# A change to a kernel

A Trainium2 kernel in raw Bass. Each change is traced through the code before it is run; then its result is given, and at the end why.

## The inputs

From the reference program:

~~~python
kernel_name = 'mk_perceiver_d1_seqx_r2_a6c956'
~~~

The reference program's inputs, by name, type and shape:

~~~text
x: float32 [8, 64, 512]
ctx_1024: float32 [8, 1601, 512]
L0_xattn_Wq: float32 [512, 512]
L0_xattn_bq: float32 [512]
L0_xattn_Wk: float32 [512, 512]
L0_xattn_bk: float32 [512]
L0_xattn_Wv: float32 [512, 512]
L0_xattn_bv: float32 [512]
L0_xattn_ln_gamma: float32 [512]
L0_xattn_ln_beta: float32 [512]
L0_attn_q_weight: float32 [512, 16, 32]
L0_attn_v_weight: float32 [512, 16, 32]
L0_attn_out_w: float32 [512, 512]
L0_attn_out_b: float32 [512]
L0_ffn_w_q: float32 [512, 512]
L0_ffn_w_k: float32 [512, 512]
L0_ffn_w_gate: float32 [512, 64]
L0_ffn_value_experts: float32 [8, 8, 512, 64]
L0_ffn_output_experts: float32 [8, 8, 64, 512]
~~~

## The kernel

This version passes the check below. Parts that the changes do not touch are left out, as marked.

~~~python
from contextlib import ExitStack
from math import sqrt
import concourse.bass as bass
from concourse import mybir
F32 = mybir.dt.float32
F32R = mybir.dt.float32r
BF16 = mybir.dt.bfloat16
ALU = mybir.AluOpType
ACT = mybir.ActivationFunctionType
AX_X = mybir.AxisListType.X
P = 128
MASKED = -1e30
LN_EPS = 1e-5
def perceiver_block(nc, a, out):
    B, S, D = a["x"].shape
    T = a["ctx_1024"].shape[1]
    N = B * S
    KC = D // P
    NT = N // P
# ... lines 20 to 24 left out
    D1 = D // H1
    H2 = 8
    D2 = D // H2
    NE = 8
    NG = S // 16
    INV1 = 1.0 / sqrt(D1)
# ... lines 31 to 33 left out
    assert (N, D, KC, NT, CH, NG) == (512, 512, 4, 4, 3, 4) and 0 < REM < P
    with ExitStack() as ctx:
        def sb(name, shape, dt=F32):
            return ctx.enter_context(nc.sbuf_tensor(name, shape, dt))
        def sem(name):
            return ctx.enter_context(nc.semaphore(name))
        raw = sb("raw", [P, NSLOT, D])
        hi = sb("hi", [P, NSLOT, D], F32R)
        lo = sb("lo", [P, NSLOT, D], F32R)
        xres = sb("xres", [P, NT, D])
        xn = sb("xn", [P, NT, D])
        qT = sb("qT", [P, KC, N])
        g32 = sb("g32", [P, KC, D])
        mb = sb("mb", [P, KC, D])
        wk = sb("wk", [P, KC, D])
        kv = sb("kv", [P, B, D])
        sx = sb("sx", [P, B, D])
        wvh = sb("wvh", [P, KC, D], F32R)
        wvl = sb("wvl", [P, KC, D], F32R)
        gh = sb("gh", [P, KC, D], F32R)
        gl = sb("gl", [P, KC, D], F32R)
        par = sb("par", [P, 3, D])
        psum_tmp = sb("psum_tmp", [P, D])
# ... lines 57 to 64 left out
        neghalf = sb("neghalf", [P, S])
        cb = sb("cb", [P, KC, P])
        scol = sb("scol", [P, KC, 4 * B])
        halves = sb("halves", [P, 48])
        hm4 = sb("hm4", [64, 4])
# ... lines 70 to 75 stand in the diff
        vareps = sb("vareps", [P, NT])
        rstd = sb("rstd", [P, NT])
        negmax = sb("negmax", [P, 2, H2])
        rz = sb("rz", [P, 2, H2])
        esum = sb("esum", [P, 2, H2])
# ... lines 81 to 84 left out
        left, right, srow = raw[0:64, 12, :], raw[0:64, 11, :], raw[:, 10, :]
# ... lines 86 to 94 left out
        vv = sxf[:, 0:NG * H1 * (D1 + 1)].rearrange("p (g h d) -> p g h d", g=NG, h=H1)
        vals = sxf[:, 0:NT * D].rearrange("p (i h e) -> p i h e", i=NT, h=H2)
        gmT = sxf[0:H2 * NE, 3136:3136 + N]
        oT = xn
        gate_rep = [wk, g32]
        o_buf = [mb, qT]
        gm_rows = nc.dram_tensor("gm_rows", [H2 * NE, N], F32).ap()
        ering = sxf[:, 2112:2112 + 2 * D].rearrange("p (r n) -> p r n", r=2)
# ... lines 103 to 109 left out
        ps = ctx.enter_context(nc.psum_tensor("ps", [P, 8, 512], F32))
        acc, mir = ps[:, 0:3, :], ps[:, 3:6, :]
        bank = [ps[:, n, :] for n in range(8)]
        ld_x, ld_qv, ld_wq, ld_wv, ld_wk, ld_par = (sem(s) for s in ("ld_x", "ld_qv", "ld_wq", "ld_wv", "ld_wk", "ld_par"))
        ld_ctx = [sem(f"ld_ctx{c}") for c in range(CH + 1)]
        ld_first, ld_second = sem("ld_first"), sem("ld_second")
# ... lines 116 to 122 stand in the diff
        xT_mm, xT_hi, xT_lo = sem("xT_mm"), sem("xT_hi"), sem("xT_lo")
        w_hi, w_lo = sem("w_hi"), sem("w_lo")
        q_mm, q_done = sem("q_mm"), sem("q_done")
        ctx_hi, ctx_lo, ctx_sum, sum_out = (sem(s) for s in ("ctx_hi", "ctx_lo", "ctx_sum", "sum_out"))
        gram_mm, cr_act, cr_dve, g_up, mir_mm, g_add, gt_mm, gh_done, gl_done = (
            sem(s) for s in ("gram_mm", "cr_act", "cr_dve", "g_up", "mir_mm", "g_add", "gt_mm", "gh_done", "gl_done"))
        m_mm, m_done, kv_mm, kv_done = (sem(s) for s in ("m_mm", "m_done", "kv_mm", "kv_done"))
        half_ones, s_mm, srow_done, sT_mm, s_done, r_mm, pick_done = (
            sem(s) for s in ("half_ones", "s_mm", "srow_done", "sT_mm", "s_done", "r_mm", "pick_done"))
        bk_near, rk_near, rv_sum, right_near, rb_done, r2_mm, r2_dve, r2_act = (
            sem(s) for s in ("bk_near", "rk_near", "rv_sum", "right_near", "rb_done", "r2_mm", "r2_dve", "r2_act"))
        att_mm, y_done, xb_done, z_done, x1_done, ob_done = (
            sem(s) for s in ("att_mm", "y_done", "xb_done", "z_done", "x1_done", "ob_done"))
        qq_done, vv_mm, vv_done, samepos_done = (sem(s) for s in ("qq_done", "vv_mm", "vv_done", "samepos_done"))
        d_mm, d_add, d_exp, sqb_mm, row_done, d_rec, nv_mm, nv_done, vv_ones = (
            sem(s) for s in ("d_mm", "d_add", "d_exp", "sqb_mm", "row_done", "d_rec", "nv_mm", "nv_done", "vv_ones"))
        lg_mm, mx_done, nm_done, e_done, eT_mm, eT_done = (
            sem(s) for s in ("lg_mm", "mx_done", "nm_done", "e_done", "eT_mm", "eT_done"))
        pT_mm, pT_hi, pT_lo, op_mm, x2_done = (sem(s) for s in ("pT_mm", "pT_hi", "pT_lo", "op_mm", "x2_done"))
        k_done, wg_hi_done, wg_lo_done, gl_mm, gT_done, gl2_mm, ge_done, g_step, gm_done = (
            sem(s) for s in ("k_done", "wg_hi_done", "wg_lo_done", "gl_mm", "gT_done", "gl2_mm", "ge_done", "g_step", "gm_done"))
        gmT_mm, gmT_done, gm_stored = (sem(s) for s in ("gmT_mm", "gmT_done", "gm_stored"))
        ld_rep = [sem("ld_rep0"), sem("ld_rep1")]
        v_zero, v_mm, v_gated, v_added = (sem(s) for s in ("v_zero", "v_mm", "v_gated", "v_added"))
        e_rec, e_scaled, num_mm, oT_done = (sem(s) for s in ("e_rec", "e_scaled", "num_mm", "oT_done"))
        o_mul, o_hi, o_lo, out_mm, fin, st_out = (sem(s) for s in ("o_mul", "o_hi", "o_lo", "out_mm", "fin", "st_out"))
# ... lines 149 to 153 left out
        def half(h):
            return slice(4 * h, 4 * h + 4)
        def parts(e):
            return NT * (e + 1) if e < 2 else 2 * NT + e - 1
        def of_tile(i):
            return slice(i * P, (i + 1) * P)
# ... lines 160 to 164 left out
        def chunk(c):
            return (slice(ROWS * c, ROWS * c + ROWS), P) if c < CH else (slice(CH * ROWS, CH * ROWS + 1), REM)
# ... lines 167 to 186 left out
        def head_block(t, c, j):
            return t[D1 * j:D1 * j + D1, D1 * c:D1 * c + D1]
        def by_head_of(t):
            return t.rearrange("p (c j d) -> p c j d", j=4, d=D1)
        def spread_heads(t):
            return t[:, 0:P].rearrange("p (c d) -> p c d", d=D1).unsqueeze(2).broadcast_to([P, KC, 4, D1])
        near_heads = headmask[:, :].rearrange("p (j d) -> p j d", d=D1).unsqueeze(1).broadcast_to([P, KC, 4, D1])
        def right_of(b):
            return raw[0:64, 4 + b, :] if b < B - 1 else psum_tmp[0:64, :]
# ... lines 196 to 198 left out
        def by_tile(t):
            return t.rearrange("p (c j d) -> p c j d", j=4, d=D1)
        def near4(rows):
            return hm4[rows, :].unsqueeze(1).unsqueeze(3).broadcast_to([rows.stop - rows.start, KC, 4, D1])
        def pair(n):
            return slice(2 * P * n, 2 * P * n + 2 * P)
        def near_heads_of(c):
            return kv[:, 2 * c:2 * c + 2, :].rearrange("p k n -> p (k n)")
# ... lines 207 to 210 left out
        def num_heads(c):
            pairs = ps[:, 0:4:3, :] if c == 0 else ps[:, num_bank(c, 0):num_bank(c, 0) + 2, :]
            return pairs[:, :, 0:8 * (D1 + 1)].rearrange("p k (h d) -> p k h d", d=D1 + 1)
# ... lines 214 to 221 left out
        def three(pe, dst, wh, wl, xh, xl, first, last):
            pe.matmul(dst, wh, xh, start=first, stop=False)
            pe.matmul(dst, wh, xl, start=False, stop=False)
            return pe.matmul(dst, wl, xh, start=False, stop=last)
        @block.sync
        def _(sp):
# ... lines 228 to 241 left out
            sp.dma_start(mb[:, :, :], blocks(a["WqT"])).then_inc(ld_wq, 16)
            sp.dma_start(kv[:, 0:4, :], blocks(a["qw"])).then_inc(ld_qv, 16)
            sp.dma_start(kv[:, 4:8, :], blocks(a["vw"])).then_inc(ld_qv, 16)
# ... lines 245 to 251 left out
            sp.dma_start(wk[:, :, :], blocks(a["WkT"])).then_inc(ld_wk, 16)
# ... lines 253 to 260 left out
            sp.dma_start(left[0:32, :], a["bk"].rearrange("(o d) -> o d", o=1).broadcast_to([32, D])).then_inc(ld_bk, 16)
            sp.dma_start(right, a["bv"].rearrange("(o d) -> o d", o=1).broadcast_to([64, D])).then_inc(ld_bv, 16)
# ... lines 263 to 265 left out
            for t, name in ((gamma, "gamma"), (beta, "beta"), (out_b, "out_b")):
                sp.dma_start(t, a[name].rearrange("(o d) -> o d", o=1).broadcast_to([P, D])).then_inc(ld_par, 16)
# ... lines 268 to 271 left out
            sp.wait_ge(w_lo, 3)
            sp.dma_start(raw[:, half(0), :], blocks(a["wq2"])).then_inc(ld_w[0], 16)
            sp.wait_ge(w_lo, 4)
            sp.dma_start(raw[:, half(1), :], blocks(a["wk2"])).then_inc(ld_w[1], 16)
            def load_expert(name, e, before):
                sp.wait_ge(w_lo, before)
# ... lines 278 to 304 left out
        def _(pool):
            pool.memset(ident[:, :], 0.0).then_inc(consts, 1)
            pool.memset(identb[:, :], 0.0).then_inc(consts, 1)
            pool.memset(headmask[:, :], 1.0).then_inc(consts, 1)
            pool.memset(causal[:, :], 0.0).then_inc(consts, 1)
            pool.memset(ones[:, :], 1.0).then_inc(consts, 1)
# ... lines 311 to 313 left out
            pool.memset(expo[:, :], -0.5).then_inc(consts, 1)
            pool.memset(neghalf[:, :], -0.5).then_inc(consts, 1)
            tie4 = tie[:, :].rearrange("p (g e) -> p g e", e=NE)
            for e in range(NE):
                pool.memset(tie4[:, :, e], float(NE - e)).then_inc(consts, 1)
            pool.wait_ge(consts, 7 + NE)
            for m in (ident, identb):
                pool.affine_select(out=m[:, :], in_=m[:, :], compare_op=ALU.not_equal, fill=1.0, base=0,
                                   pattern=[[-1, P]], channel_multiplier=1).then_inc(consts, 1)
            hm = headmask[:, :].rearrange("p (h d) -> p h d", d=D1)
            pool.affine_select(out=hm, in_=hm, compare_op=ALU.is_ge, fill=0.0, base=0,
                               pattern=[[-D1, 4], [0, D1]], channel_multiplier=1).then_inc(consts, 1)
            pool.wait_ge(consts, 10 + NE)
            pool.affine_select(out=hm, in_=hm, compare_op=ALU.is_ge, fill=0.0, base=D1 - 1,
                               pattern=[[D1, 4], [0, D1]], channel_multiplier=-1).then_inc(consts, 1)
# ... lines 329 to 331 left out
            def sums(b, first):
                n = 0
                for t in range(1, NSLOT):
                    c, k = (t // ROWS, P) if t < CH * ROWS else (CH, REM)
                    if first and t == 1:
                        pool.wait_ge(ld_first, 16)
                        pool.wait_ge(ld_second, 16)
                        pool.wait_ge(w_lo, 1)
# ... lines 340 to 350 left out
            def masks():
                cz = causal[:, :].rearrange("p (r j) -> p r j", j=S)
                for n, (fill, base, step) in enumerate(((MASKED, -S, -1), (0.0, -S, 0), (MASKED, 0, -1))):
                    if n:
                        pool.wait_ge(bfconst, n)
                    pool.affine_select(out=cz, in_=cz, compare_op=ALU.is_ge, fill=fill, base=base,
                                       pattern=[[0, 2 * KC], [step, S]], channel_multiplier=1).then_inc(bfconst, 1)
# ... lines 358 to 378 left out
            pool.wait_ge(kv_mm, B)
# ... lines 380 to 394 left out
        def _(act):
            def xT_high(n, ks=range(KC)):
                for k in ks:
                    act.wait_ge(xT_mm, KC * (n + n // 2) + k + 1)
                    act.activation(gh[:, k, :], bank[xT_bank(n, k)][:, :], ACT.Copy).then_inc(xT_hi, 1)
            def ctx_high(b, c, first):
# ... lines 401 to 404 left out
                act.activation(hi[0:k, r, :], raw[0:k, r, :], ACT.Copy).then_inc(ctx_hi, 1)
            def first_high(c, t):
# ... lines 407 to 411 left out
                act.activation(hi[:, r, :], raw[:, r, :], ACT.Copy).then_inc(first_hi if t < ROWS - 1 else ctx_hi, 1)
            def cross_rows(b):
# ... lines 414 to 416 left out
                for m in range(2):
                    act.activation(cross[:, m, :], bank[3 + m][:, :], ACT.Copy).then_inc(cr_act, 1)
                if isinstance(b, int) and b == B - 1:
                    act.wait_ge(s_mm, 1)
                    act.activation(srow, bank[7][:, :], ACT.Copy).then_inc(srow_done, 1)
# ... lines 422 to 425 left out
            def upper_copy():
                act.activation(upper(g32f, 5 * P), acc[:, :, 0:3 * P], ACT.Copy).then_inc(g_up, 1)
                act.activation(last_block(g32f), acc[:, 2, 3 * P:4 * P], ACT.Copy).then_inc(g_up, 1)
            def gh_high(b):
# ... lines 430 to 433 left out
                act.activation(lower(ghf), mir[:, 0:2, :].rearrange("p m n -> p (m n)")[:, 0:6 * P].rearrange("p (m n) -> p m n", m=3),
                               ACT.Copy).then_inc(gh_done, 1)
                act.activation(upper(ghf, 5 * P), upper(g32f, 5 * P), ACT.Copy).then_inc(gh_done, 1)
                act.activation(last_block(ghf), last_block(g32f), ACT.Copy).then_inc(gh_done, 1)
            def m_copy(b, ms=range(KC)):
                for m in ms:
                    act.wait_ge(m_mm, b * 4 + m + 1)
                    act.activation(mb[:, m, :], bank[6 + m % 2][:, :], ACT.Copy).then_inc(m_done, 1)
# ... lines 442 to 446 left out
            act.activation(wvh[:, :, :], mb[:, :, :], ACT.Copy).then_inc(w_hi, 1)
# ... lines 448 to 451 left out
            for m in range(2):
                act.activation(cross[:, m, :], bank[3 + m][:, :], ACT.Copy).then_inc(cr_act, 1)
            ctx_high(1, 0, False)
            act.wait_ge(gt_mm, 1)
            act.activation(lower(g32f), mir[:, 0:2, :].rearrange("p m n -> p (m n)")[:, 0:6 * P].rearrange("p (m n) -> p m n", m=3),
                           ACT.Copy).then_inc(gh_done, 1)
# ... lines 458 to 461 left out
            act.activation(wvh[:, :, :], wv_raw, ACT.Copy).then_inc(w_hi, 1)
            act.wait_ge(gh_done, 1)
            act.wait_ge(g_add, 5)
            act.activation(gh[:, :, :], g32[:, :, :], ACT.Copy).then_inc(gh_done, 2)
# ... lines 466 to 480 left out
            def w_high(n, slot, count):
                act.wait_ge(ld_w[slot], 16 * count)
                act.activation(hi[:, half(slot), :], raw[:, half(slot), :], ACT.Copy).then_inc(w_hi, 1)
            m_copy(B - 2, (0,))
            act.wait_ge(sT_mm, 1)
            act.activation(scol[:, :, :].rearrange("p k (b r) -> p k b r", r=4),
                           bank[7][:, :].rearrange("p (k b r) -> p k b r", k=KC, b=B)[:, :, :, 0:4], ACT.Copy).then_inc(s_done, 1)
# ... lines 488 to 490 left out
            def right_part(b):
                act.wait_ge(right_near, 1)
                act.activation(right_of(b), right, ACT.Copy, scale=batch_of[:, b:b + 1]).then_inc(rb_done, 1)
            def last_gh_high():
# ... lines 495 to 497 left out
                act.activation(upper(ghf, 5 * P), upper(g32f, 5 * P), ACT.Copy).then_inc(gh_done, 1)
                act.activation(last_block(ghf), last_block(g32f), ACT.Copy).then_inc(gh_done, 1)
                act.wait_ge(gt_mm, B)
                act.activation(lower(ghf), mir[:, 0:2, :].rearrange("p m n -> p (m n)")[:, 0:6 * P].rearrange("p (m n) -> p m n", m=3),
                               ACT.Copy).then_inc(gh_done, 1)
            def group_spread(n):
                act.wait_ge(r2_mm, n + 1)
                src = group_bank(n).rearrange("p (m d) -> p m d", d=D1)
                dst = kv[:, groups[n][0]:groups[n][1], :].rearrange("p b (c j d) -> p (b c) j d", j=4, d=D1)
                for j in range(4):
                    act.activation(dst[:, :, j, :], src, ACT.Copy, scale=headmask[:, D1 * j:D1 * j + 1]).then_inc(r2_act, 1)
            for b in range(4):
                right_part(b)
# ... lines 511 to 516 stand in the diff
            group_spread(2)
            right_part(B - 1)
            m_copy(B - 1, (1,))
            w_high(W_OUT, 1, 1)
            m_copy(B - 1, (2, 3))
            def xT_pair_high(n, h):
                for k in range(KC):
                    act.wait_ge(xT_mm, pair_base(n, h) + k + 1)
                    act.activation(gh[:, k, pair(h)], bank[xT_bank(n, k)][:, pair(h)], ACT.Copy).then_inc(xT_hi, 1)
            xT_pair_high(1, 0)
            xT_pair_high(1, 1)
            for k in range(KC):
                act.wait_ge(q_mm, KC + k + 1)
                act.activation(grouped(qT[:, k, :]), natural(q1_bank(k)[:, :]), ACT.Copy).then_inc(q_done, 1)
# ... lines 531 to 534 left out
            def values_out(g):
                act.wait_ge(vv_mm, g + 1)
                act.activation(vv[:, g, :, 0:D1], vv_bank(g)[:, :].rearrange("p (h d) -> p h d", d=D1), ACT.Copy,
                               scale=INV1).then_inc(vv_done, 1)
            def near_high(c):
                act.wait_ge(pT_mm, c + 1)
                act.activation(natural(wvh[:, c, :]), grouped(turn_bank(c)[:, :]), ACT.Copy).then_inc(pT_hi, 1)
# ... lines 542 to 552 left out
            act.activation(wg_hi, wg_raw, ACT.Copy).then_inc(wg_hi_done, 1)
# ... lines 554 to 566 left out
            for k in range(KC):
                act.wait_ge(q_mm, 2 * KC + k + 1)
                act.activation(qT[:, k, :], q2_bank(k)[:, :], ACT.Copy, scale=SCALE2).then_inc(q_done, 1)
            w_high(W_VE, 0, 3)
            act.wait_ge(gl_mm, 1)
            act.activation(gateT[0:H2 * NE, :], bank[0][0:H2 * NE, :], ACT.Copy).then_inc(gT_done, 1)
# ... lines 573 to 576 left out
            def expert_high(w, used):
                act.wait_ge(ld_w[w % 2], 16 * (3 + w // 2))
                act.wait_ge(used[0], used[1])
                act.activation(hi[:, half(w % 2), :], raw[:, half(w % 2), :], ACT.Copy).then_inc(w_hi, 1)
            for e in range(NE):
                if e:
                    expert_high(e + 1, (v_mm, e * NT))
                if e < NT:
                    exps(e)
                if e == 0:
                    act.wait_ge(gmT_mm, 1)
                    act.activation(gmT, bank[2][0:H2 * NE, :], ACT.Copy).then_inc(gmT_done, 1)
            def o_high(e, i):
                act.wait_ge(o_mul, NT * e + i + 1)
# ... lines 591 to 598 stand in the diff
            for e in range(2, NE):
                expert_high(NE + e, (out_mm, e - 1))
                act.wait_ge(o_mul, parts(e))
                act.activation((wvh, gh)[e % 2][:, :, :], o_buf[e % 2][:, :, :], ACT.Copy).then_inc(o_hi, 1)
        @block.tensor
        def _(pe):
            def value_query_products():
                pe.wait_ge(ld_qv, 32)
                pe.wait_ge(g_up, 2)
                for c in range(KC):
                    for k in range(KC):
                        for j in range(4):
                            cols = slice(c * P + D1 * j, c * P + D1 * j + D1)
                            mm = pe.matmul(head_block(bank[0], c, j), kv[:, k, cols], kv[:, 4 + k, cols], start=(k == 0), stop=(k == KC - 1))
# ... lines 613 to 622 left out
            def first_transposes(part):
                if part == 0:
                    pe.wait_ge(consts, 11 + NE)
# ... lines 626 to 632 left out
            def first_queries(cs):
                for c in cs:
                    if c == 0:
                        pe.wait_ge(w_lo, 1)
                    if c >= 2:
                        pe.wait_ge(q_done, c - 1)
                    for k in range(KC):
                        if c == 0:
                            pe.wait_ge(xT_lo, max(KC - 1, k + 1))
                        cols = slice(c * P, (c + 1) * P)
                        mm = three(pe, bank[6 + c % 2][:, :], wvh[:, k, cols], wvl[:, k, cols], gh[:, k, :], gl[:, k, :],
                                   k == 0, k == KC - 1)
                    mm.then_inc(q_mm, 1)
            def gram(b, first, between=None):
                second = isinstance(b, int) and b == 1
                for c in range(CH + 1):
# ... lines 649 to 651 left out
                    for t in range(r.start, r.stop):
# ... lines 653 to 668 left out
                        block = [slice(m * P, (m + 1) * P) for m in range(KC)]
# ... lines 670 to 673 left out
                        def high_product(m):
                            cols, dst, x, opens, closes = high[m]
                            pe.matmul(dst, hi[0:kk, t, cols], x, start=start and opens, stop=stop and closes, skip_group_check=True)
# ... lines 677 to 683 left out
                        pe.matmul(acc[:, 0, P:3 * P], w, lb[:, 1:3, :], start=False, stop=stop, skip_group_check=True)
                        pe.matmul(mir[:, 2, 0:2 * P], w, lb[:, 0:4:3, :], start=start, stop=stop, skip_group_check=True)
# ... lines 686 to 688 left out
                        pe.matmul(acc[:, 1, P:3 * P], w, lb[:, 2:4, :], start=False, stop=stop, skip_group_check=True)
                        pe.matmul(mir[:, 2, 2 * P:4 * P], w, lb[:, 0:2, :], start=False, stop=stop, skip_group_check=True)
# ... lines 691 to 697 left out
                        pe.matmul(mir[:, 0, :], w, lb, start=start, stop=stop, skip_group_check=True)
# ... lines 699 to 701 left out
                        mm = pe.matmul(mir[:, 1, :], w, lb, start=start, stop=stop, skip_group_check=True)
# ... lines 703 to 720 left out
            def m_part(b, m, first):
                if first and m == 0:
                    pe.wait_ge(w_lo, 2)
# ... lines 724 to 727 left out
                if not first and m == 0:
                    pe.wait_ge(kv_done, b)
                if not (first and m < 2):
                    pe.wait_ge(m_done, b * 4 + m - 1)
                for k in range(KC):
                    rows = slice(m * P, (m + 1) * P)
                    mm = three(pe, bank[6 + m % 2][:, :], gh[:, k, rows], gl[:, k, rows], wvh[:, k, :], wvl[:, k, :],
                               k == 0, k == KC - 1)
                mm.then_inc(m_mm, 1)
# ... lines 737 to 759 stand in the diff
                halfway()
# ... lines 761 to 766 stand in the diff
            first_queries((1,))
            value_query_products()
            g_transposes(0)
            first_queries((2, 3))
            gram(1, False)
            products_of(0, True, lambda: mirror(1), lambda: g_transposes(1))
            with pe.Fori(2, B - 1) as b:
                kv_part(b - 2)
                gram(b, False)
                products_of(b - 1, False, lambda: mirror(b), lambda: g_transposes(b))
            kv_part(B - 3, range(0, 2))
            gram(B - 1, False, lambda: kv_part(B - 3, range(2, KC)))
            def row_sums():
                pe.wait_ge(half_ones, 2)
                pe.wait_ge(sum_out, B)
                pe.wait_ge(m_done, 4 * (B - 2))
# ... lines 783 to 792 left out
            def sum_rows():
# ... lines 794 to 796 left out
                for k in range(KC):
                    pe.matmul(bank[0][32:64, :], scol[:, k, :], wk[:, k, :], start=(k == 0), stop=(k == KC - 1))
                    mm = pe.matmul(bank[0][0:32, :], scol[:, k, :], wv_again[:, k, :], start=(k == 0), stop=(k == KC - 1))
                mm.then_inc(r_mm, 1)
            def group_corrections(n):
# ... lines 802 to 807 left out
                pe.wait_ge(kv_done, end)
                pe.matmul(group_bank(n), ident[:, :], kv[:, first:end, 0:P], start=True, stop=False, skip_group_check=True)
                pe.wait_ge(rb_done, end)
                at = group_bank(n).rearrange("p (b m) -> p b m", m=P)
                for c in range(KC):
                    for j in range(4):
                        cols = slice(c * P + D1 * j, c * P + D1 * j + D1)
                        mm = pe.matmul(at[D1 * j:D1 * j + D1, :, D1 * c:D1 * c + D1], left[:, cols], raw[0:64, 4 + first:4 + end, cols],
                                       start=False, stop=True, skip_group_check=True)
                mm.then_inc(r2_mm, 1)
            def attend(i):
                if i == 0:
                    pe.wait_ge(mir_mm, B)
                    pe.wait_ge(g_add, 5 * B)
                if i == 1:
                    pe.wait_ge(rk_near, 1)
                    pe.wait_ge(right_near, 1)
                if i == 0:
                    pe.wait_ge(r2_dve, 2)
                elif i < NT - 1:
                    pe.wait_ge(r2_act, 4 * i)
                else:
                    pe.wait_ge(kv_done, B)
                for c in range(KC):
                    for b in (2 * i, 2 * i + 1):
                        cols = slice(c * P, (c + 1) * P)
                        p0 = S * (b % 2)
                        mm = pe.matmul(att_bank(i)[p0:p0 + S, cols], qT[:, c, b * S:(b + 1) * S], kv[:, b, cols],
                                       start=True, stop=True)
                mm.then_inc(att_mm, 1)
# ... lines 838 to 849 left out
            kv_part(B - 2)
            attend(0)
            m_part(B - 1, 0, False)
            attend(1)
            group_corrections(2)
            m_part(B - 1, 1, False)
            attend(2)
# ... lines 857 to 862 left out
            def half_norms(c):
                pe.wait_ge(qq_done, c + 1)
                for g in range(NG):
                    col = c % 2 * NG * 4 + g
                    mm = pe.matmul(norm_bank(c)[:, col:col + 3 * NG + 1:NG], xn[:, c, g * P:(g + 1) * P],
                                   headmask[:, :].rearrange("p (h d) -> p h d", d=D1)[:, :, 0], start=True, stop=True)
                if c % 2:
                    mm.then_inc(sqb_mm, 1)
            def project_1(n, cs):
                for c in cs:
                    if n == 0:
                        pe.wait_ge(y_done, (3, 2, 0, 4)[c])
                    for k in range(KC):
                        if c == 0:
                            pe.wait_ge(xT_lo, KC + KC * n + k + 1)
                        cols = slice(c * P, (c + 1) * P)
                        mm = three(pe, q1_bank(c)[:, pair(n)], hi[:, k, cols], lo[:, k, cols], gh[:, k, pair(n)], gl[:, k, pair(n)],
                                   k == 0, k == KC - 1)
                    if n:
# ... lines 882 to 895 stand in the diff
            project_1(1, range(3, KC))
            half_norms(1)
            def distances(p):
                if p:
                    pe.wait_ge(d_add, 4)
                pe.wait_ge(qq_done, 2 * p + 2)
                for cg in range(2):
                    for j in range(4):
                        row = slice(D1 * j, D1 * j + D1)
                        other = xn[row, 2 * p:2 * p + 2, :].rearrange("p c (g s n) -> p (c g) s n", s=2, n=S)[:, :, cg, :]
                        pe.matmul(ps[S * cg:S * cg + S, near_bank(j), :], neghalf[row, :], other, start=True, stop=False,
                                  skip_group_check=True)
                pe.wait_ge(q_done, KC + 2 * p + 2)
                for c in range(2):
                    for g in range(NG):
                        for cg in range(2):
                            tok = slice(g * P + S * cg, g * P + S * cg + S)
                            for j in range(4):
                                row = slice(D1 * j, D1 * j + D1)
                                dst = ps[S * cg:S * cg + S, near_bank(j), c * 2 * P + g * S:c * 2 * P + g * S + S]
                                mm = pe.matmul(dst, qT[row, 2 * p + c, tok], qT[row, 2 * p + c, tok], start=False, stop=True,
                                               skip_group_check=True)
# ... lines 918 to 927 left out
            def near_values(c):
# ... lines 929 to 934 left out
                for g in range(NG):
                    for j in range(4):
                        for cg in range(2):
                            row = slice(S * cg, S * cg + S)
                            col = (g % 2) * 4 + j
                            mm = pe.matmul(bank[num_bank(c, g)][row, col * (D1 + 1):(col + 1) * (D1 + 1)],
                                           near_heads_of(c)[row, j * 2 * P + g * S:j * 2 * P + g * S + S],
                                           vv[row, g, 4 * c + j, :], start=True, stop=True, skip_group_check=True)
                mm.then_inc(nv_mm, 1)
            def turn_values(c):
                pe.wait_ge(nv_done, c + 1)
                for g in range(NG):
                    tok = slice(g * P, (g + 1) * P)
                    mm = pe.transpose(turn_bank(c)[:, tok], mb[:, c, tok], ident[:, :])
# ... lines 949 to 970 left out
            def out_part(i, ks):
                for k in ks:
                    pe.wait_ge(pT_lo, k + 1)
                    rows = slice(i * P, (i + 1) * P)
# ... lines 975 to 978 left out
            pe.wait_ge(w_lo, 4)
# ... lines 980 to 995 left out
            def queries(c, h):
                if h == 0:
                    pe.wait_ge(x2_done, c + 1)
                for k in range(KC):
                    if c == 0:
                        pe.wait_ge(xT_lo, pair_base(2, h) + k + 1)
                    cols = slice(c * P, (c + 1) * P)
                    mm = three(pe, q2_bank(c)[:, pair(h)], hi[:, k, cols], lo[:, k, cols], gh[:, k, pair(h)], gl[:, k, pair(h)],
# ... lines 1004 to 1006 left out
            def keys(c):
                for k in range(KC):
                    cols = slice(c * P, (c + 1) * P)
                    mm = three(pe, bank[2 + c][:, :], hi[:, 4 + k, cols], lo[:, 4 + k, cols], gh[:, k, :], gl[:, k, :],
# ... lines 1011 to 1014 left out
            pe.wait_ge(w_lo, 5)
# ... lines 1016 to 1025 left out
            pe.wait_ge(w_lo, 6)
# ... lines 1027 to 1032 left out
            def logits_2(i):
                if i == 0:
# ... lines 1035 to 1037 left out
                    pe.wait_ge(bfconst, 3)
                if i == 2:
                    pe.wait_ge(e_done, 2 * H2)
                pe.matmul(bank[i % 2][:, :], identb[:, :], causal[:, :], start=True, stop=False, skip_group_check=True)
            def logits_of_heads(i):
                for n in range(4):
                    if i == 0 and n == KC - 1:
                        pe.wait_ge(k_done, KC)
                    for b in range(2):
                        tok = slice(i * P + b * S, i * P + b * S + S)
                        for hh in range(2):
                            j = slice(D2 * hh, D2 * hh + D2)
                            mm = pe.matmul(bank[i % 2][j, n * P + b * S:n * P + b * S + S], qT[j, n, tok], mb[j, n, tok],
                                           start=False, stop=(n == 3 and b == 1), skip_group_check=True)
# ... lines 1052 to 1058 left out
            def value_block(e, i):
                if e:
                    pe.wait_ge(v_gated, e * NT + i - 3)
                for k in range(KC):
                    rows = slice(i * P, (i + 1) * P)
                    mm = three(pe, bank[4 + i][:, :], gh[:, k, rows], gl[:, k, rows], hi[:, 4 * (e % 2) + k, :],
                               lo[:, 4 * (e % 2) + k, :], k == 0, k == KC - 1)
                mm.then_inc(v_mm, 1)
            def weigh(i):
# ... lines 1068 to 1070 left out
                for n in range(4):
                    for b in range(2):
                        row = slice(b * S, b * S + S)
                        col = 2 * P * (i % 2) + n * S
                        for hh in range(2):
                            mm = pe.matmul(bank[2 * (i // 2) + b][hh * D2:(hh + 1) * D2, col:col + S], vals[row, i, 2 * n + hh, :],
                                           kv[row, i, n * P + hh * S:n * P + hh * S + S], start=True, stop=True, skip_group_check=True)
                if i % 2:
                    mm.then_inc(num_mm, 2)
            for e in range(NE):
# ... lines 1081 to 1085 left out
                pe.wait_ge(w_lo, e + 7)
# ... lines 1087 to 1095 left out
            def output_products(e):
                pe.wait_ge(w_lo, e + (7 + NE))
                bh, bl = ((wvh, wvl), (gh, gl))[e % 2]
                for i in range(NT):
# ... lines 1100 to 1108 left out
                    for k in range(KC):
                        rows = slice(i * P, (i + 1) * P)
# ... lines 1111 to 1119 left out
        def _(dve):
# ... lines 1121 to 1139 left out
            def ctx_low(b, c):
                r, k = chunk(c)
                dve.wait_ge(ctx_hi, b * 4 + c + 1)
                dve.tensor_tensor(lo[0:k, r, :], raw[0:k, r, :], hi[0:k, r, :].bitcast(F32), ALU.subtract).then_inc(ctx_lo, 1)
# ... lines 1144 to 1148 left out
            def g_sums(b, first):
# ... lines 1150 to 1156 left out
                g = g32[:, 3, :].rearrange("p (m n) -> p m n", n=P)[:, 0:4:3, :]
                dve.tensor_tensor(g, g, cross[:, 1, :].rearrange("p (m n) -> p m n", n=P)[:, 0:4:3, :], ALU.add).then_inc(g_add, 1)
                dve.wait_ge(g_add, b * 5 + 3)
                dve.wait_ge(mir_mm, b + 1)
                g = upper(g32f, 5 * P)
# ... lines 1162 to 1170 stand in the diff
                                  lower(ghf).bitcast(F32), ALU.subtract).then_inc(gl_done, 1)
            def gl_upper(b):
                dve.wait_ge(g_add, b * 5 + 5)
                dve.wait_ge(gh_done, b * 3 + 3)
                dve.tensor_tensor(upper(glf, 5 * P), upper(g32f, 5 * P), upper(ghf, 5 * P).bitcast(F32), ALU.subtract).then_inc(gl_done, 1)
                dve.tensor_tensor(last_block(glf), last_block(g32f), last_block(ghf).bitcast(F32), ALU.subtract).then_inc(gl_done, 1)
            def kv_keep(b):
                dve.wait_ge(kv_mm, b + 1)
                dve.tensor_copy(kv[:, b, 0:P], bank[6][:, 0:P]).then_inc(kv_done, 1)
            def kv_spread(b):
                dve.wait_ge(kv_mm, b + 1)
                dve.tensor_tensor(by_head_of(kv[:, b, :]), spread_heads(bank[6]), near_heads, ALU.mult).then_inc(kv_done, 1)
# ... lines 1183 to 1185 left out
            def first_low(c, t):
                if t < ROWS - 1:
                    dve.wait_ge(first_hi, (ROWS - 1) * c + t + 1)
                else:
                    dve.wait_ge(ctx_hi, c + 1)
# ... lines 1191 to 1196 stand in the diff
            dve.wait_ge(ld_x, 16)
            for i in range(NT):
                norm_front(0, i)
            for i in range(NT):
                first_low(2, i)
            for i in range(NT):
                norm_back(0, i)
            ctx_low(0, 3)
            dve.wait_ge(w_hi, 1)
            dve.tensor_tensor(wvl[:, :, :], mb[:, :, :], wvh[:, :, :].bitcast(F32), ALU.subtract).then_inc(w_lo, 1)
# ... lines 1207 to 1213 left out
            ctx_low(1, 0)
            dve.wait_ge(c_mm, 1)
            dve.wait_ge(consts, 11 + NE)
# ... lines 1217 to 1219 left out
            ctx_low(1, 1)
            query_copy(3)
            sum_copy(0)
            ctx_low(1, 2)
            dve.wait_ge(w_hi, 2)
            dve.tensor_tensor(wvl[:, :, :], wv_raw, wvh[:, :, :].bitcast(F32), ALU.subtract).then_inc(w_lo, 1)
            dve.wait_ge(gh_done, 3)
            dve.tensor_tensor(gl[:, :, :], g32[:, :, :], gh[:, :, :].bitcast(F32), ALU.subtract).then_inc(gl_done, 3)
            ctx_low(1, 3)
# ... lines 1229 to 1232 left out
            dve.tensor_reduce(hm4[:, :], sub.rearrange("p (n j) -> p j n", j=4), AX_X, ALU.add).then_inc(pick_done, 1)
            dve.tensor_reduce(which[:, :], sub.rearrange("p (n j) -> p n j", j=4), AX_X, ALU.add).then_inc(pick_done, 1)
            dve.wait_ge(pick_done, 2)
            dve.tensor_tensor(batch_of[:, :], which[:, 0:B], which[:, B:2 * B], ALU.add).then_inc(pick_done, 1)
            cross_copy(1, False)
# ... lines 1238 to 1255 stand in the diff
                dve.tensor_tensor(lo[:, half(slot), :], raw[:, half(slot), :], hi[:, half(slot), :].bitcast(F32),
                                  ALU.subtract).then_inc(w_lo, 1)
            sum_copy(B - 1)
            cross_copy(B - 1, False)
            g_sums(B - 1, False)
            dve.wait_ge(ld_bk, 16)
            top, low = slice(0, 32), slice(32, 64)
            dve.tensor_tensor(by_tile(left[top, :]), by_tile(left[top, :]), near4(top), ALU.mult).then_inc(bk_near, 1)
# ... lines 1264 to 1268 left out
            dve.tensor_tensor(by_tile(left[low, :]), by_tile(bank[0][low, :]), near4(low), ALU.mult).then_inc(rk_near, 1)
            dve.wait_ge(rv_sum, 1)
            dve.wait_ge(pick_done, 3)
            dve.tensor_tensor(by_tile(right), by_tile(right), near4(slice(0, 64)), ALU.mult).then_inc(right_near, 1)
            def group_spread(n):
                dve.wait_ge(r2_mm, n + 1)
                for b in range(groups[n][0], groups[n][1]):
                    m = b - groups[n][0]
                    dve.tensor_tensor(by_head_of(kv[:, b, :]), spread_heads(group_bank(n)[:, m * P:(m + 1) * P]), near_heads,
                                      ALU.mult).then_inc(r2_dve, 1)
            def last_gl_low():
# ... lines 1280 to 1286 stand in the diff
            def part1_out(i):
                dve.wait_ge(s_norm[0], i + 1)
                dve.wait_ge(att_mm, i + 1)
                dve.tensor_tensor(xn[:, i, :], xn[:, i, :], att_bank(i)[:, :], ALU.add).then_inc(y_done, 1)
                dve.wait_ge(y_done, i + 1)
# ... lines 1292 to 1314 left out
            part1_out(1)
            norm_back(2, 0)
            part1_residual(1)
            part1_out(2)
# ... lines 1319 to 1326 stand in the diff
            xT_pair_low(1, 1, range(KC))
            dve.memset(vv[:, :, :, D1:D1 + 1], 1.0).then_inc(vv_ones, 1)
            w_low(W_OUT, 1)
            def row_part(m):
                dve.wait_ge(sqb_mm, m + 1)
                if m == 0:
                    dve.wait_ge(kv_mm, B)
# ... lines 1334 to 1346 left out
            def values_out(g):
                dve.wait_ge(vv_mm, g + 1)
                dve.tensor_scalar(vv[:, g, :, 0:D1], vv_bank(g)[:, :].rearrange("p (h d) -> p h d", d=D1), INV1, None,
                                  ALU.mult).then_inc(vv_done, 1)
            def near_norm(c):
                dve.wait_ge(nv_mm, c + 1)
                dve.reciprocal(rowrec[:, c, :].rearrange("p (k h) -> p k h", k=2), num_heads(c)[:, :, :, D1]).then_inc(d_rec, 1)
                dve.wait_ge(d_rec, c + 1)
                per_head = rowrec[:, c, :].rearrange("p (k h) -> p k h", k=2).unsqueeze(3).broadcast_to([P, 2, 8, D1])
                dve.tensor_tensor(mb[:, c, :].rearrange("p (k h d) -> p k h d", k=2, d=D1), num_heads(c)[:, :, :, 0:D1], per_head,
# ... lines 1357 to 1439 left out
            for k in range(KC):
                dve.wait_ge(q_mm, 3 * KC + k + 1)
                dve.tensor_copy(mb[:, k, :], bank[2 + k][:, :]).then_inc(k_done, 1)
                gate_part(k)
            def gated(e, i):
                g = gm.rearrange("p (i h e) -> p i h e", i=NT, h=H2)[:, i, :, e:e + 1]
                dve.wait_ge(v_mm, e * NT + i + 1)
# ... lines 1447 to 1451 left out
            def expert_lo(w):
                dve.wait_ge(w_hi, w + 7)
                dve.tensor_tensor(lo[:, half(w % 2), :], raw[:, half(w % 2), :], hi[:, half(w % 2), :].bitcast(F32),
                                  ALU.subtract).then_inc(w_lo, 1)
            dve.wait_ge(gm_done, 1)
            for e in range(NE):
                if e < NT:
                    unit_max(e)
                expert_lo(e + 1)
                for i in range(NT if e < NE - 1 else 3):
# ... lines 1462 to 1464 left out
                    if e < NT and i == 2:
                        unit_eT(e, kv[:, e, :])
            def o_times(e, i):
                if e == 0:
                    dve.wait_ge(num_mm, 2 * (i // 2) + 2)
                    dve.wait_ge(ld_rep[0], 32)
                    dve.tensor_tensor(by_batch(mb[:, :, of_tile(i)]), num_tile(i), by_batch(gate_rep[0][:, :, of_tile(i)]),
                                      ALU.mult).then_inc(o_mul, 1)
                else:
                    dve.wait_ge(oT_done, i + 1)
                    dve.wait_ge(ld_rep[1], 32)
                    dve.tensor_tensor(qT[:, :, of_tile(i)], oT[:, :, of_tile(i)], gate_rep[1][:, :, of_tile(i)], ALU.mult).then_inc(o_mul, 1)
# ... lines 1477 to 1480 left out
            def o_plain(i):
                dve.tensor_copy(by_batch(oT[:, :, of_tile(i)]), num_tile(i)).then_inc(oT_done, 1)
            o_times(0, 0)
            o_times(0, 1)
# ... lines 1485 to 1504 stand in the diff
            for e in range(2, NE):
                dve.wait_ge(ld_rep[e % 2], 32 * (e // 2 + 1))
                dve.wait_ge(o_hi, parts(e - 2))
                dve.tensor_tensor(o_buf[e % 2][:, :, :], oT[:, :, :], gate_rep[e % 2][:, :, :], ALU.mult).then_inc(o_mul, 1)
                expert_lo(NE + e)
# ... lines 1510 to 1515 left out
def kernel(x, ctx_1024, L0_xattn_Wq, L0_xattn_bq, L0_xattn_Wk, L0_xattn_bk, L0_xattn_Wv, L0_xattn_bv,
# ... lines 1517 to 1521 left out
    D = x.shape[-1]
    E = L0_ffn_value_experts.shape[0]
    host = {
# ... lines 1525 to 1528 left out
        "qw": L0_attn_q_weight.reshape(D, D), "vw": L0_attn_v_weight.reshape(D, D),
        "owT": L0_attn_out_w.T, "out_b": L0_attn_out_b,
        "wq2": L0_ffn_w_q, "wk2": L0_ffn_w_k, "wg": L0_ffn_w_gate,
        "ve": L0_ffn_value_experts.transpose(0, 2, 1, 3).reshape(E, D, D),
        "oe": L0_ffn_output_experts.reshape(E, D, D),
# ... lines 1534 to 1544 left out
~~~

## The check

Each version is built for the chip and then run in the instruction-level simulator with its race detector on. The run must end, and the outputs must be finite and agree with the reference within bounds. A version can fail by a data race, a semaphore race, a deadlock, NaN or inf, wrong values, a read of memory that it has not written, or a refusal by the build. The simulator fills memory that was never written with NaN and refuses most reads of bytes that still belong to an earlier tile.

## Change 1, to the kernel above

~~~diff
--- before.py
+++ after.py
@@ -70,6 +70,7 @@
         which = sb("which", [64, 16])
         batch_of = sb("batch_of", [64, B])
         ones = sb("ones", [P, 1])
+        blank = sb("blank", [P, D], BF16)
         expo = sb("expo", [P, NT])
         stats = sb("stats", [P, NT, 6])
         mv = sb("mv", [P, NT, 2])
@@ -116,7 +117,7 @@
         first_hi, first_lo = sem("first_hi"), sem("first_lo")
         ld_bk, ld_bv, ld_wv2, ld_wg = (sem(s) for s in ("ld_bk", "ld_bv", "ld_wv2", "ld_wg"))
         ld_w = [sem("ld_w0"), sem("ld_w1")]
-        consts, bfconst = sem("consts"), sem("bfconst")
+        consts, bfconst, blank_set = sem("consts"), sem("bfconst"), sem("blank_set")
         c_mm, c_done, ld_bq = sem("c_mm"), sem("c_done"), sem("ld_bq")
         s_stats, s_aggr, s_var, s_rstd, s_norm = (
             [sem(f"{s}{n}") for n in range(4)] for s in ("s_stats", "s_aggr", "s_var", "s_rstd", "s_norm"))
@@ -511,6 +512,8 @@
             m_copy(B - 2, (3,))
             last_gh_high()
             group_spread(1)
+            act.wait_ge(kv_mm, B - 1)
+            act.activation(kv[:, B - 2, 0:P], bank[6][:, 0:P], ACT.Copy).then_inc(kv_done, 1)
             for b in range(4, 7):
                 right_part(b)
             m_copy(B - 1, (0,))
@@ -591,8 +594,8 @@
                 act.activation((wvh, gh)[e][:, :, of_tile(i)], o_buf[e][:, :, of_tile(i)], ACT.Copy).then_inc(o_hi, 1)
             o_high(0, 0)
             o_high(0, 1)
+            expert_high(NE + 1, (v_mm, NE * NT))
             o_high(0, 2)
-            expert_high(NE + 1, (v_mm, NE * NT))
             o_high(0, 3)
             for i in range(NT):
                 o_high(1, i)
@@ -737,23 +740,31 @@
             def kv_part(b, cs=range(KC)):
                 if cs.start == 0:
                     pe.wait_ge(m_done, b * 4 + 4)
-                last = isinstance(b, int) and b == B - 1
-                if last:
-                    pe.wait_ge(rb_done, B)
                 for c in cs:
                     for k in range(KC):
                         for j in range(4):
                             cols = slice(c * P + D1 * j, c * P + D1 * j + D1)
                             mm = pe.matmul(head_block(bank[6], c, j), wk[:, k, cols], mb[:, k, cols],
-                                           start=(k == 0 and not (last and c)), stop=(k == KC - 1 and not last), skip_group_check=last)
-                if last:
+                                           start=(k == 0), stop=(k == KC - 1))
+                if cs.stop == KC:
+                    mm.then_inc(kv_mm, 1)
+            def last_kv_part():
+                b = B - 1
+                for k in range(KC):
+                    pe.wait_ge(m_done, b * 4 + max(k, KC - 2) + 1)
+                    if k == KC - 1:
+                        pe.wait_ge(rb_done, B)
                     for c in range(KC):
                         for j in range(4):
                             cols = slice(c * P + D1 * j, c * P + D1 * j + D1)
-                            mm = pe.matmul(head_block(bank[6], c, j), left[:, cols], right_of(b)[:, cols],
-                                           start=False, stop=True, skip_group_check=True)
-                if cs.stop == KC:
-                    mm.then_inc(kv_mm, 1)
+                            pe.matmul(head_block(bank[6], c, j), wk[:, k, cols], mb[:, k, cols],
+                                      start=(k == 0 and c == 0), stop=False, skip_group_check=True)
+                for c in range(KC):
+                    for j in range(4):
+                        cols = slice(c * P + D1 * j, c * P + D1 * j + D1)
+                        mm = pe.matmul(head_block(bank[6], c, j), left[:, cols], right_of(b)[:, cols],
+                                       start=False, stop=True, skip_group_check=True)
+                mm.then_inc(kv_mm, 1)
             def products_of(b, first, halfway, between):
                 m_part(b, 0, first)
                 m_part(b, 1, first)
@@ -761,6 +772,11 @@
                 m_part(b, 2, first)
                 m_part(b, 3, first)
                 between()
+            def run_in():
+                pe.wait_ge(blank_set, 1)
+                for _ in range(9):
+                    pe.matmul(bank[7][:, :], blank[:, 0:P], blank[:, :], start=True, stop=True)
+            run_in()
             gram(0, True)
             first_queries((0,))
             mirror(0)
@@ -882,14 +898,15 @@
                         mm.then_inc(q_mm, 1)
             for m in range(2, KC):
                 m_part(B - 1, m, False)
+            last_kv_part()
             transposes_1(0)
             transposes_1(1)
-            kv_part(B - 1)
+            attend(NT - 1)
+            pe.wait_ge(w_lo, 3)
+            project_1(0, range(1))
             pe.wait_ge(xT_lo, 2 * KC)
             transposes_1(2)
-            attend(NT - 1)
-            pe.wait_ge(w_lo, 3)
-            project_1(0, range(KC))
+            project_1(0, range(1, KC))
             transposes_1(3)
             project_1(1, range(3))
             half_norms(0)
@@ -1162,9 +1179,6 @@
                 dve.tensor_tensor(g, g, mir[:, :, 0:3 * P], ALU.add).then_inc(g_add, 1)
                 g = last_block(g32f)
                 dve.tensor_tensor(g, g, mir[:, 2, 3 * P:4 * P], ALU.add).then_inc(g_add, 1)
-            def gl_low(b):
-                gl_lower(b)
-                gl_upper(b)
             def gl_lower(b):
                 dve.wait_ge(gh_done, b * 3 + 1)
                 dve.tensor_tensor(lower(glf), mir[:, 0:2, :].rearrange("p m n -> p (m n)")[:, 0:6 * P].rearrange("p (m n) -> p m n", m=3),
@@ -1191,6 +1205,7 @@
                 r = ROWS * c + t
                 dve.tensor_tensor(lo[:, r, :], raw[:, r, :], hi[:, r, :].bitcast(F32), ALU.subtract
                                   ).then_inc(first_lo if t < ROWS - 1 else ctx_lo, 1)
+            dve.memset(blank[:, :], 0.0).then_inc(blank_set, 1)
             for c in range(2):
                 for t in range(ROWS):
                     first_low(c, t)
@@ -1238,18 +1253,22 @@
             g_sums(1, False)
             ctx_low(2, 0)
             sum_copy(1)
-            gl_low(1)
+            gl_lower(1)
             kv_keep(0)
             with dve.Fori(2, B - 1) as b:
-                for c in range(1, 4):
+                ctx_low(b, 1)
+                gl_upper(b - 1)
+                for c in range(2, 4):
                     ctx_low(b, c)
                 cross_copy(b, False)
                 ctx_low(b + 1, 0)
                 sum_copy(b)
                 g_sums(b, False)
-                gl_low(b)
+                gl_lower(b)
                 kv_keep(b - 1)
-            for c in range(1, 4):
+            ctx_low(B - 1, 1)
+            gl_upper(B - 2)
+            for c in range(2, 4):
                 ctx_low(B - 1, c)
             def w_low(n, slot):
                 dve.wait_ge(w_hi, n + 3)
@@ -1280,7 +1299,6 @@
                 dve.wait_ge(gh_done, B * 3 - 1)
                 dve.tensor_tensor(upper(glf, 5 * P), upper(g32f, 5 * P), upper(ghf, 5 * P).bitcast(F32), ALU.subtract).then_inc(gl_done, 1)
                 dve.tensor_tensor(last_block(glf), last_block(g32f), last_block(ghf).bitcast(F32), ALU.subtract).then_inc(gl_done, 1)
-                kv_keep(B - 2)
                 dve.wait_ge(gh_done, B * 3)
                 dve.tensor_tensor(lower(glf), mir[:, 0:2, :].rearrange("p m n -> p (m n)")[:, 0:6 * P].rearrange("p (m n) -> p m n", m=3),
                                   lower(ghf).bitcast(F32), ALU.subtract).then_inc(gl_done, 1)
@@ -1319,8 +1337,8 @@
             norm_back(2, 1)
             part1_residual(2)
             norm_back(2, 2)
+            kv_spread(B - 1)
             xT_pair_low(1, 0, range(KC))
-            kv_spread(B - 1)
             part1_out(3)
             part1_residual(3)
             norm_back(2, 3)
@@ -1485,20 +1503,20 @@
             o_low(0, 0)
             o_low(0, 1)
             gated(NE - 1, 3)
+            o_plain(0)
+            o_plain(1)
+            expert_lo(NE + 1)
             o_times(0, 2)
-            o_plain(0)
+            o_times(0, 3)
             o_low(0, 2)
-            o_plain(1)
-            o_plain(2)
-            o_times(0, 3)
-            o_plain(3)
+            o_times(1, 0)
             o_low(0, 3)
-            expert_lo(NE + 1)
-            o_times(1, 0)
             o_times(1, 1)
             o_low(1, 0)
+            o_plain(2)
             o_times(1, 2)
             o_low(1, 1)
+            o_plain(3)
             o_times(1, 3)
             o_low(1, 2)
             o_low(1, 3)
~~~

### Trace

1. The diff in order:
- New SBUF tensor `blank`, [P, 512] BF16, 1024 bytes per partition.
- New semaphore `blank_set`.
- ACT: after `group_spread(1)`, it waits `kv_mm` B-1, copies bank 6 to `kv[:, B-2, 0:P]` and increments `kv_done`.
- ACT tail: `expert_high(NE + 1)` moves before `o_high(0, 2)`.
- PE: the last case of `kv_part` becomes `last_kv_part`, k outermost, with per-k `m_done` waits (bank 6).
- PE: `run_in`, nine matmuls into bank 7.
- PE: `last_kv_part` goes before `transposes_1(0)`; `attend(3)` and `project_1(0, c=0)` go before `transposes_1(2)`.
- DVE: `gl_low` removed; `blank` memset; `gl_upper(b-1)` moves behind `ctx_low(b, 1)`; `kv_keep(B-2)` removed; `kv_spread(B-1)` goes before `xT_pair_low(1, 0)`; the tail is reordered.

2. `blank` and `run_in`. The DVE memset covers every byte and increments `blank_set` to 1; PE waits for 1. The matmul has K=128, M=128, N=512, bf16 operands in SBUF and fp32 output filling one 2 KiB bank: legal. Each has start and stop set, so a later group on bank 7 that opens with start overwrites zeros. The printed `m_part` opens with `k == 0`. No other engine has read bank 7 at kernel start, and later readers wait on later PE increments.

3. Space. Printed big tensors: raw/hi/lo with 13 slots (ROWS=4, CH=3) 79872; six [P,4,512] fp32 49152; kv and sx 32768; four F32R 32768; par 6144; psum_tmp 2048. Sum 202752. Printed small ones: 256+2048+512+192 and about 500 more, near 206250. Lines 57 to 64 and 81 to 84 are left out (ident, identb, headmask, causal and others, around 2.5 KiB from their uses). That gives roughly 208800, plus 1024 about 209800, before other left-out tensors such as `tie`, against about 208 KiB. `cross` may be a tensor of its own or a view; the total cannot be closed from print. This is a residual risk, not a finding.

4. `kv_keep(B-2)` on ACT. B=8. DVE now makes `kv_done` 1..6 through keeps 0..5, ACT makes 7, `kv_spread(7)` makes 8. Can the 7th increment overtake the 6th? `kv_part(6)` needs `m_done` 28, copies of m_part(6), whose m=0 waited `kv_done` 6. So ACT's `kv_mm` 7 lies behind the sixth. Increment 8 needs `kv_mm` 8, behind `m_part(7, 0)`, which waited `kv_done` 7. Every threshold has one possible set of increments.

5. Does ACT block at the new wait? `kv_mm` 7 needs `kv_part(6)`; its `m_done` 28 comes from `m_copy(B - 2, (3,))`, earlier on ACT. `group_spread(1)`, also earlier, shows PE needs only the first four `right_part` results for group 1. Lines 838 to 849 of PE are left out; `group_corrections(2)`, which needs the later ones, is printed after `kv_part(B - 2)`. No cycle in print. Bank 6 is next written by `m_part(7, 0)` behind `kv_done` 7, so the ACT read is protected from a collision.

6. Readers of `kv[:, 6, 0:P]`: `group_corrections(2)` waits `kv_done` end. ACT's `group_spread(2)` overwrites it after `r2_mm` 3, which PE raises after that wait. `attend(3)` waits only `kv_done` 8 for kv[6], but PE passed `r2_act` 8 in `attend(2)`. Removing the keep from `last_gl_low` removes its `kv_mm` 7 wait; the lower subtraction still waits `gh_done` 24, which ACT raises after `gt_mm` 8. The free-gl condition rests on ACT's lines 495 to 497, left out, as it already does for the upper pair written before the removed keep.

7. `last_kv_part`: b=7. k=0,1,2 wait `m_done` 31, k=3 waits 32. Is bank 6 free? m=2 used bank 6 and its copy is `m_done` 31, so yes. k=2 reads mb[2], covered by 31; k=3 by 32. Start is set only for k=0, c=0, once for each j: four outputs of 32 partitions, one per quadrant. The Trainium skill's PSUM page says such a start clears bits over bank × quadrant, so c=1..3 at k=0 find clear bits and overwrite. Their disjoint columns then accumulate for k=1..3. No start follows in that bank within this group, so nothing is lost. `left` by `right_of(7)` adds after `rb_done` 8, waited at k=3.

8. Do `transposes_1(0)` and `(1)`, now after it, hit bank 6 before `kv_spread`? `xT_bank` is left out. In the earlier order `kv_part(B-1)` wrote bank 6 right after those transposes with no wait on `xT_hi`; had their results sat there they would have been destroyed. So bank 6 is not among them. `attend(3)` waits `kv_done` 8, hence bank 6 has been read by then.

9. DVE/PE cycle there: `kv_spread(7)` needs `kv_mm` 8, which needs ACT's `m_copy(B - 1, (2, 3))` and `right_part(7)`; ACT reaches `xT_pair_high(1, 0)` only later. Fine. `project_1(0, c=0)` waits `y_done` 3 (`part1_out(2)`, earlier on DVE) and `xT_lo` 5..8 from `xT_pair_low(1, 0)`, fed by `transposes_1(1)`. `w_lo` 3 cannot come after `xT_pair_low(1, 1)`, since in the earlier order that needed `transposes_1(3)` behind it; `part1_out(3)` is fed by `attend(3)`, still ahead of the wait. `transposes_1(2)` keeps its `xT_lo` 8 wait.

10. DVE loop, b=2: `ctx_low(2,1)`, `gl_upper(1)` waits `g_add` 10, `gh_done` 6. PE does `gram(2)` before `products_of(1)`, so the gl upper part is needed only later. Can ACT overwrite upper g32 for batch 2 first? `upper_copy` follows gram(2), which needs `ctx_low(2,3)`, behind `gl_upper(1)` on DVE's FIFO. Middle b=4 is the same with `gl_upper(3)`.

11. Last trip: b=6 ends with `gl_lower(6)`, `kv_keep(5)` waiting `kv_mm` 6, raised by `kv_part(5, range(2, KC))` inside `gram(7)`. `gl_upper(6)` now follows. If gram(7) waited for full `gl_done` 21 before that callback, it would be a cycle. Those gram lines are left out. What gram overwrites in mir is read only by `gl_lower` and `g_sums`; `gl_upper` reads SBUF alone, so bank reuse needs only the first increment of the batch. Open, with no printed fault.

12. Tail. `expert_high(9)` waits `v_mm` 32, independent of o_mul; `expert_lo(9)` waits `w_hi` 16 and raises `w_lo` 16, wanted by output e=1. ACT needs only o_mul 2 before it: both given. o_mul order is (0,0..3),(1,0..3), matching `NT * e + i + 1`; o_low keeps the same order. `o_low(1,0)` needs o_high(1,0), o_mul 5, issued. `o_times(1,2)` needs oT_done 3, from `o_plain(2)` above it; (1,3) follows `o_plain(3)`. `o_plain(0)`, `(1)` follow num_mm 2, `(2)`, `(3)` follow num_mm 4. Could output products overwrite num banks before `o_plain(2)`? Lines 1100 to 1108 are left out; formerly `o_low(0,0)` already preceded `o_plain(0)`, so o_lo alone could not have guarded bank 0.

13. Weighing: no printed line gives a fault. Riskiest new access is `last_kv_part` on bank 6, closed by `m_done` 31 and the single start per quadrant. Residual risks are the deferred `gl_upper(6)` against gram's unseen wait (a deadlock) and the space total. The forecast is that it passes.

Verdict before the run: it passes the check (chance of passing: 80 in 100).

### Result

The version passed the check. It also gave the right result on a Trainium2 chip.

## Why change 1 passed

A near version failed with a data race:

~~~text
PsumBankConflict: PSUM bank conflict (core 0): Activation READ(ps) and the earlier PE WRITE(ps) both use PSUM bank 6, partitions 0-31, and nothing orders them: the earlier instruction is PE instruction #2233 and engine Activation is only synchronized with PE instructions through #2220.
Prior Instruction I-2254 :  PE Matmult wait:S[m_done]>=29 out=[dt.float32@ps_set+3072:[[4096, 32], [1, 32]]] in=[dt.float32@mb_set:[[2048, 128], [1, 32]], dt.float32@wk_set:[[2048, 128], [1, 32]]] start_tensor_calc=True stop_tensor_calc=False tile_size=(128, 32) tile_position=(0, 0) 
[cut]
~~~

From that version to this one:

~~~diff
--- before.py
+++ after.py
@@ -752,5 +752,5 @@
                 b = B - 1
                 for k in range(KC):
-                    pe.wait_ge(m_done, b * 4 + k + 1)
+                    pe.wait_ge(m_done, b * 4 + max(k, KC - 2) + 1)
                     if k == KC - 1:
                         pe.wait_ge(rb_done, B)
~~~

The easiest place to break is the early start of `last_kv_part`. The old `kv_part(B - 1)` waited for `m_done` 32 before touching bank 6. The new one begins directly after `m_part(B - 1, 3, False)`, and that part has waited only for `m_done` 30.

`m_part(7, 2)` put its result in `bank[6 + m % 2]`, bank 6. ACT's `m_copy(B - 1, (2, 3))` reads it and raises `m_done` to 31. `b * 4 + max(k, KC - 2) + 1` gives 31, 31, 31, 32, so even the k=0 write waits for that copy, although its operand `mb[:, 0, :]` was ready at 29.

The near version used `b * 4 + k + 1`: 29, 30, 31, 32. Its message shows a PE Matmult with `wait:S[m_done]>=29` writing bank 6, and an Activation READ of that bank that nothing orders with it. The message does not name the read's instruction; it is likely the m=2 copy. The wait covered the `mb` operand and not the bank's last reader.

Two rules decide: the message's, that two engines' accesses to one PSUM bank need an order, and the Trainium skill's PSUM page, that such accesses in one bank and quadrant collide and must be guarded by semaphore. The k=0 start would also overwrite sums not yet copied. The near version on a chip: not run.

The trace in hindsight. Step 7 decided it: "m=2 used bank 6 and its copy is `m_done` 31" is exactly the guard that the near version lacked.

Step 11 is false in "read only by `gl_lower` and `g_sums`". ACT reads `mir` too: `lower(ghf)` is copied from `mir[:, 0:2, :]`, and the `cross` copies read `bank[3 + m]`, banks 3 and 4, which lie in `mir`.

The pass settles, for the simulator, the space total of step 3, the possible cycle of step 11 and the late `o_plain` reads of step 12. Steps 3, 5, 6, 8, 11 and 12 leaned on left-out lines; step 8 inferred `xT_bank` from the old order.

To carry over. When a PE group is moved up and its single wait is split per operand slice, check that the first write's wait also covers the last reader of its PSUM bank, and not just the slice it reads.
